# A change to a kernel

A Trainium2 kernel in raw Bass. Each change is traced through the code before it is run; then its result is given, and at the end why.

## The inputs

From the reference program:

~~~python
kernel_name = 'mk_xattn_ffn_d1_seqx_r4_ab06d1'
~~~

The reference program's inputs, by name, type and shape:

~~~text
x: float32 [4, 1024, 256]
ctx_1024: float32 [4, 64, 256]
mask_Bx1xSxS2_ik1: int32 [4, 1, 1024, 64]
L0_xattn_Wq: float32 [256, 256]
L0_xattn_bq: float32 [256]
L0_xattn_Wk: float32 [256, 16]
L0_xattn_bk: float32 [16]
L0_xattn_Wv: float32 [256, 16]
L0_xattn_bv: float32 [16]
L0_xattn_Wo: float32 [256, 256]
L0_xattn_bo: float32 [256]
L0_ffn_mix_kernel: float32 [3, 256]
L0_ffn_W1: float32 [9, 256, 64]
L0_ffn_b1: float32 [9, 64]
L0_ffn_W2: float32 [9, 64, 256]
L0_ffn_b2: float32 [9, 256]
L0_ffn_Wo1: float32 [256, 64]
L0_ffn_bo1: float32 [64]
L0_ffn_Wo2: float32 [64, 9]
L0_ffn_bo2: float32 [9]
L0_ffn_gamma: float32 [256]
L0_ffn_beta: float32 [256]
~~~

## The kernel

This version passes the check below. Parts that the changes do not touch are left out, as marked.

~~~python
from contextlib import ExitStack
import numpy as np
import concourse.bass as bass
from concourse import mybir
F32 = mybir.dt.float32
F32R = mybir.dt.float32r
BF16 = mybir.dt.bfloat16
I32 = mybir.dt.int32
ALU = mybir.AluOpType
ACT = mybir.ActivationFunctionType
AX = mybir.AxisListType
P = 128
B, S, D = 4, 1024, 256
SK = 64
H, DK = 16, 16
NPATH, DM = 9, 64
CH = 512
NJ = S // CH
NT = CH // P
KD = D // P
NPAIR = H // 2
NM = 5
EPS = 1e-5
# ... lines 24 to 62 left out
def layer_program(nc, x, ctx, mask, Wq, bq, Wk, bk, Wv, bv, Wo, bo, mixk, W1, b1, W2, b2,
                  Wo1, bo1, Wo2, bo2, gamma, beta, consts, out):
    with ExitStack() as stack:
        def sb(name, shape, dt=F32):
            return stack.enter_context(nc.sbuf_tensor(name, shape, dt))
        def sem(name):
            return stack.enter_context(nc.semaphore(name))
# ... lines 70 to 72 left out
        wqh, wql = sb("wqh", [P, KD, D], F32R), sb("wql", [P, KD, D], F32R)
        w1h, w1l = sb("w1h", [P, KD, NM * P], F32R), sb("w1l", [P, KD, NM * P], F32R)
        w2h, w2l = sb("w2h", [P, NM, D], F32R), sb("w2l", [P, NM, D], F32R)
        wo = sb("wo", [P, KD, D])
        wo2 = sb("wo2", [P, NPATH])
# ... lines 78 to 80 left out
        bqs = sb("bqs", [P, KD])
        bks = sb("bks", [P, 1])
        bvs = sb("bvs", [P, DK])
        bos, gms, bts = sb("bos", [P, D]), sb("gms", [P, D]), sb("bts", [P, D])
        b1s = sb("b1s", [P, NM])
        bo2s = sb("bo2s", [P, NPATH])
# ... lines 87 to 90 left out
        krep = sb("krep", [P, B, SK])
        vall = sb("vall", [P, B, DK])
        kmx = sb("kmx", [P, 4 * SK], F32R)
# ... lines 94 to 100 stand in the diff
        mb = sb("mb", [P, NT, 2, SK], BF16)
        mT = sb("mT", [P, NJ, CH], BF16)
        ln1 = ln_buffers("1")
        ln2 = ln_buffers("2")
        ln3 = ln_buffers("3")
        xh1 = sb("xh1", [P, NT, D])
        xTh, xTl = sb("xTh", [P, KD, CH], F32R), sb("xTl", [P, KD, CH], F32R)
        q = sb("q", [P, KD, CH])
        qr = sb("qr", [P, KD, CH], F32R)
        mx = sb("mx", [P, NT, H])
        nm = sb("nm", [P, NT, 4, 2 * H], BF16)
        nmT = sb("nmT", [P, CH], BF16)
        e = sb("e", [P, NPAIR, CH])
        ctx_in = e[0:SK, 0:2, :].rearrange("p a (b d) -> p (a b) d", d=D)
# ... lines 115 to 117 left out
        osb = sb("osb", [P, KD, CH])
        x1 = sb("x1", [P, NJ, NT, D])
        xh2 = sb("xh2", [P, NJ, NT, D])
# ... lines 121 to 124 left out
        hs = sb("hs", [P, NM, CH])
# ... lines 126 to 130 left out
        w1_32 = hs_flat[:, 0:KD * NM * P].rearrange("p (c n) -> p c n", c=KD)
        w2_32 = hs_flat[:, KD * NM * P:KD * NM * P + NM * D].rearrange("p (m n) -> p m n", m=NM)
# ... lines 133 to 135 left out
        oh = sb("oh", [P, NT, DM], BF16)
        x1b = sb("x1b", [P, NJ, NT, D])
        xh2f = sb("xh2f", [P, NT, D])
        y = sb("y", [P, NT, D])
        bc32 = y[:, 0, :].rearrange("p (c n) -> p c n", c=KD)
        ps = stack.enter_context(nc.psum_tensor("ps", [P, 8, CH], F32))
        ident = cst[:, C_ID:C_ID + P]
        ident_b = cst[:, C_IB:C_IB + P // 2].bitcast(BF16)
        mask_ident = cst[:, C_MI:C_MI + CH // 2].bitcast(BF16)
        max_rows = cst[:, C_SM:C_SM + 2 * SK].bitcast(BF16)
        def bf16_bank(bank):
            return ps[:, bank, 0:CH // 2].bitcast(BF16)
# ... lines 148 to 153 left out
        s_bc32, s_bcr = sem("spread_constants_loaded"), sem("spread_constants_rounded")
        s_init = sem("memsets_done")
        s_wqh, s_wql, s_w1h, s_w1l = sem("wq_hi"), sem("wq_lo"), sem("w1_hi"), sem("w1_lo")
# ... lines 157 to 167 stand in the diff
        s_mTp, s_mT = sem("maskT_in_psum"), sem("maskT_copied")
        s_xTp, s_xTh, s_xTl = sem("xT_in_psum"), sem("xT_hi"), sem("xT_lo")
        s_qp, s_q, s_qr = sem("q_in_psum"), sem("q_copied"), sem("q_rounded")
        s_sn, s_mx = sem("scores_for_max"), sem("max_taken")
# ... lines 172 to 178 left out
        s_x2p, s_x2T = sem("x2T_in_psum"), sem("x2T_copied")
        s_early1, s_early2, s_early, s_earlyh = sem("early_one_term"), sem("early_two_terms"), sem("early_mixed"), sem("early_hi")
# ... lines 181 to 193 left out
        def at(b, per_row, n):
            return b * per_row + n
# ... lines 196 to 198 left out
        SPREAD_BANKS = (0, 1, 4, 5)
        def quarter(g):
            return slice(32 * g, 32 * g + 32)
# ... lines 202 to 208 stand in the diff
        LAST_GROUPS = ((0, 1), (2,), (3,))
        BEFORE_TAIL = NJ * (B - 1)
        TAIL_LN = (ln3, ln2)
        NFA, NFV, NU = NM, NM + 3, 2 * NM + 3
        class Path:
            def __init__(self, filled, read_by_act, read_by_dve, hi_done, lo_done):
                self.s_f, self.s_fa, self.s_fv, self.s_hh, self.s_hl = filled, read_by_act, read_by_dve, hi_done, lo_done
            def filled(self, b, j, use):
                return self.count(b, j, NU, self.uses.index(use) + 1)
            def read_by_act(self, b, j, n):
                return self.count(b, j, NFA, n)
            def read_by_dve(self, b, j, n):
                return self.first + self.count(b, j, NFV, n)
        class Usual(Path):
# ... lines 223 to 226 left out
            def count(self, b, j, per, n):
                return at(b, NJ * per, j * per + n)
# ... lines 229 to 243 left out
        class Last(Path):
            uses = ["h4", "h0", "h1", "gate", "h2", "h3", "rep0", "rep1", "rep2", "rep3", "rep4", "w2a", "w2b", "w2c"]
            banks = {"h4": 4, "h0": 0, "h1": 1, "h2": 2, "h3": 3, "gate": 5, "rep0": 0, "rep1": 1, "rep2": 2, "rep3": 3,
# ... lines 247 to 249 left out
            def count(self, b, j, per, n):
                return n
# ... lines 252 to 265 left out
        usual, last = Usual(s_f, s_fa, s_fv, s_hh, s_hl), Last(s_lf, s_lfa, s_lfv, s_lhh, s_lhl)
# ... lines 267 to 272 left out
        def _(sp):
# ... lines 274 to 279 left out
            def next_inputs(b, j):
# ... lines 281 to 284 left out
                sp.dma_start(xin[:, j], xr[:, b + 1, j]).then_inc(s_x[j], 16)
# ... lines 286 to 331 left out
        def _(pe):
# ... lines 333 to 361 left out
            def mask_transposed(b, j, mask_bank):
                pe.wait_ge(s_mb, at(b, NJ, j + 1))
                if mask_bank == 2:
                    pe.wait_ge(s_mx, at(b, NJ * NT, j * NT))
# ... lines 366 to 370 left out
            def t1(b, j, bank, mask_bank=2):
# ... lines 372 to 380 left out
                pe.wait_ge(s_qr, at(b, NJ, j))
                for c in range(KD):
                    if bank == 0:
                        pe.wait_ge(s_x2T, at(b, NJ * KD, (j - 2) * KD + c + 1))
                    for k in range(NT):
                        mm = nc.tensor.transpose(ps[:, bank + c, k * P:(k + 1) * P], xh1[:, k, c * P:(c + 1) * P], ident)
# ... lines 387 to 389 left out
            def wq(b, j, bank, first_f=False):
# ... lines 391 to 393 left out
                elif bank == 0:
                    pe.wait_ge(s_x2T, at(b, NJ * KD, (j - 1) * KD))
                for m in range(KD):
                    ms = slice(m * P, (m + 1) * P)
                    two_pass(ps[:, bank + m, :], (lambda k: wqh[:, k, ms], lambda k: wql[:, k, ms]), lambda k: xTh[:, k, :])
                    third_pass(ps[:, bank + m, :], lambda k: wqh[:, k, ms], lambda k: xTl[:, k, :]).then_inc(s_qp, 1)
            def scores_for_max(b, j, k, banks):
                if k == 0:
# ... lines 402 to 417 stand in the diff
                for m in range(KD):
                    for a in range(2):
                        r = half_rows(a)
                        mm = nc.tensor.matmul(ps[:, bank + a, m * 256:(m + 1) * 256], qr[r, m, ks], kmx[r, :],
                                              start=False, stop=(m == KD - 1))
                mm.then_inc(s_sn, 1)
# ... lines 424 to 430 left out
            def scores_transposed(b, j, t, front):
                if t == 0:
# ... lines 433 to 438 left out
                    pe.wait_ge(s_mx, at(b, NJ * NT, (j + 1) * NT))
                for g in range(4):
                    if t and g % 2 == 0:
                        pe.wait_ge(s_e, at(b, NJ * 4, j * 4 + g // 2 + 1))
                    nc.tensor.matmul(ps[:, 2 + g, :], kst[quarter(g), :], q[quarter(g), t, :], start=True, stop=False)
                for g in (0, 2, 1, 3):
                    r = half_rows(g // 2)
                    nc.tensor.matmul(ps[:, 2 + g, :], mask_ident[r, 0:P], mT[r, j, :], start=False, stop=False)
                if t == 0:
                    pe.wait_ge(s_nT, at(b, NJ, j + 1))
                for g in range(4):
                    nc.tensor.matmul(ps[:, 2 + g, :], max_rows[quarter(g), t * P:(t + 1) * P], nmT[quarter(g), :],
                                     start=False, stop=True).then_inc(s_st, 1)
            def pv(b, j, front, f):
                pe.wait_ge(s_km, at(b, 3, 3))
                if front and f:
# ... lines 455 to 466 stand in the diff
                                              e[:, p, k * P:(k + 1) * P], start=(p == 0), stop=(p == NPAIR - 1))
                mm.then_inc(s_dn, 1)
            def spread(b, j):
                pe.wait_ge(s_rd, at(b, NJ, j + 1))
                pe.wait_ge(s_osb, at(b, NJ, j + 1))
                for c in range(KD):
                    for k in range(NT):
                        mm = nc.tensor.matmul(ps[:, SPREAD_BANKS[k], c * P:(c + 1) * P], bc[quarter(k), c, :],
                                              rDs[quarter(k), :], start=True, stop=True)
                mm.then_inc(s_bc, 1)
            def project_out(b, j, tiles):
                pe.wait_ge(s_oT, at(b, 2 * NJ, 2 * j + tiles[0] // 2 + 1))
                for k in tiles:
                    for c in range(KD):
                        mm = nc.tensor.matmul(ps[:, k // 2, (k % 2) * D:(k % 2 + 1) * D], osb[:, c, k * P:(k + 1) * P],
# ... lines 482 to 490 left out
            def take_slot(b, j, use, L):
                if L is last:
                    if use == "h4":
                        pe.wait_ge(s_x2T, at(b, NJ * KD, NJ * KD))
# ... lines 495 to 515 left out
            def w1(b, j, m, L=usual):
# ... lines 517 to 521 left out
                third_pass(o, lambda k: w1h[:, k, ms], lambda k: xml[:, k, js]).then_inc(L.s_f, 1)
# ... lines 523 to 544 left out
            def w2_product(b, j, k, terms, L=usual):
# ... lines 546 to 551 left out
                for m in range(NM):
                    r = rows_of(m)
                    if terms == "hi":
                        if k == 0:
                            pe.wait_ge(L.s_hh, L.count(b, j, NM, m + 1))
                        nc.tensor.matmul(o, L.hi(m, r)[:, ks], w2h[0:r, m, :], start=(m == 0), stop=False)
                        nc.tensor.matmul(o, L.hi(m, r)[:, ks], w2l[0:r, m, :], start=False, stop=False)
                    else:
                        if k == 0:
                            pe.wait_ge(L.s_hl, L.first + L.count(b, j, NM, m + 1))
                        mm = nc.tensor.matmul(o, L.lo(m, r)[:, ks], w2h[0:r, m, :], start=False, stop=(m == NM - 1))
                if k == L.w2[group][-1] and terms == "lo":
                    mm.then_inc(L.s_f, 1)
            def w2_tiles(b, j, tiles, L=usual):
                for k in tiles:
                    w2_product(b, j, k, "hi", L)
                    w2_product(b, j, k, "lo", L)
            def step(n, front, f, after, late=None):
                banks = banks_for_max(n, f)
# ... lines 571 to 576 stand in the diff
                    scores_transposed(*n, 1, front)
                if f:
                    w1(*f, 0)
                    w1(*f, 4)
                if n and not late:
                    scores_transposed(*n, 1, front)
                if front and not late and n != (0, 0):
                    wq(*front, fb)
                if not n:
                    values()
# ... lines 587 to 599 stand in the diff
                    t1(*after, 6, 1)
                if n:
                    spread(*n)
                if f:
                    rep(*f, 1)
                    if front:
                        scores_for_max(*front, 0, banks)
# ... lines 607 to 613 stand in the diff
                    wq(*after, fb)
                if n:
                    project_out(*n, (0, 1))
                if f:
                    rep(*f, 3)
                    if front:
                        scores_for_max(*front, 2, banks)
# ... lines 621 to 623 left out
                if f and front:
                    scores_for_max(*front, 3, banks)
                if f and front:
                    w2_tiles(*f, (0, 1, 2, 3))
                elif f:
# ... lines 629 to 685 left out
        def _(act):
# ... lines 687 to 698 left out
            def split_ffn_weights():
                act.wait_ge(s_wf, 16 * WF_LOADS)
                nc.scalar.activation(w1h[:, :, :], w1_32, ACT.Copy).then_inc(s_w1h, 1)
                nc.scalar.activation(w2h[:, 0:4, :], w2_32[:, 0:4, :], ACT.Copy)
                r = DM + NPATH
                nc.scalar.activation(w2h[0:r, 4, :], w2_32[0:r, 4, :], ACT.Copy).then_inc(s_w2h, 1)
# ... lines 705 to 707 left out
            def copies_t1(b, j, bank, first=False, mask_bank=2):
# ... lines 709 to 711 left out
                act.wait_ge(s_qp, at(b, NJ * KD, j * KD))
                for c in range(KD):
                    act.wait_ge(s_xTp, at(b, NJ * KD, j * KD + c + 1))
                    nc.scalar.activation(xTh[:, c, :], ps[:, bank + c, :], ACT.Copy).then_inc(s_xTh, 1)
                if first:
                    mask_copy(b, j, mask_bank)
            def q_copy(b, j, bank):
                if (b, j) == (0, 0):
                    act.wait_ge(s_bq, 16)
                act.wait_ge(s_st, at(b, NJ * NPAIR, j * NPAIR))
# ... lines 722 to 727 stand in the diff
                nc.scalar.activation(nmT[:, :], bf16_bank(bank), ACT.Copy).then_inc(s_nT, 1)
            def softmax_exp(b, j, half):
                act.wait_ge(s_dn, at(b, NJ, j))
                for i in (2 * half, 2 * half + 1):
                    act.wait_ge(s_st, at(b, NJ * NPAIR, j * NPAIR + 2 * i + 2))
                    bank = 2 + 2 * (i % 2)
                    nc.scalar.activation(e[:, 2 * i:2 * i + 2, :], ps[:, bank:bank + 2, :], ACT.Exp).then_inc(s_e, 1)
            def pv_copy(b, j):
                act.wait_ge(s_o, at(b, NJ, j + 1))
                act.wait_ge(s_wo, at(b, 2 * NJ, 2 * j))
                nc.scalar.activation(osb[:, :, :], ps[:, 0:2, :], ACT.Copy).then_inc(s_osb, 1)
            def copy_t2(b, j, bank=0):
                act.wait_ge(s_xm, at(b, NJ * KD, 0))
                for c in range(KD):
                    act.wait_ge(s_x2p, at(b, NJ * KD, j * KD + c + 1))
                    nc.scalar.activation(x2T[:, c, 1 + j * CH:1 + (j + 1) * CH], ps[:, bank + c, :], ACT.Copy).then_inc(s_x2T, 1)
            def layernorm1_apply(b, j):
                act.wait_ge(s_xTp, at(b, NJ * KD, j * KD))
                act.wait_ge(s_ln1b, at(b, NJ, j + 1))
                for k in range(NT // 2 if (b, j) == (0, 0) else NT):
                    a = nc.scalar.activation(xh1[:, k, :], xin[:, j, k, :], ACT.Identity,
                                             bias=ln1[5][:, k:k + 1], scale=ln1[7][:, k:k + 1])
                a.then_inc(s_ln1, 1)
            def layernorm2_apply(b, j):
                act.wait_ge(s_ln2b, at(b, NJ, j + 1))
                for k in range(NT):
                    a = nc.scalar.activation(xh2[:, j, k, :], x1[:, j, k, :], ACT.Identity,
                                             bias=ln2[5][:, k:k + 1], scale=ln2[7][:, k:k + 1])
                a.then_inc(s_ln2, 1)
            def mixed_hi(b, j):
                for c in range(KD):
                    act.wait_ge(s_xm, at(b, NJ * KD, j * KD + c + 1))
                    nc.scalar.activation(xmh[:, c, j * CH:(j + 1) * CH], xm[:, c, :], ACT.Copy).then_inc(s_xmh, 1)
            def early_mixed_hi(b):
                for c in range(KD):
                    act.wait_ge(s_early, at(b, KD, c + 1))
                    nc.scalar.activation(xmh[:, c, 0:CH - 1], xm[:, c, 0:CH - 1], ACT.Copy).then_inc(s_earlyh, 1)
            def hidden(b, j, m, L=usual):
                act.wait_ge(L.s_f, L.filled(b, j, f"h{m}"))
                bank = L.bank(j, f"h{m}")
                if L is not last and m == 0:
                    act.wait_ge(s_hl, 1 + at(b, NJ * NM, j * NM))
                if m == 4:
                    if L is last:
                        act.wait_ge(s_dn, at(b, NJ, NJ))
                        act.wait_ge(s_f, usual.filled(b, 0, "gate"))
                    nc.scalar.activation(thT[DM:, :], ps[DM:, bank, :], ACT.Tanh, bias=b1s[DM:, 4:5]).then_inc(s_th, 1)
                    nc.scalar.activation(L.h(4, slice(0, DM)), ps[0:DM, bank, :], ACT.Identity,
                                         bias=b1s[0:DM, 4:5]).then_inc(L.s_fa, 1)
                else:
                    nc.scalar.activation(L.h(m), ps[:, bank, :], ACT.Identity, bias=b1s[:, m:m + 1]).then_inc(L.s_fa, 1)
            def keep_xh2(b, j):
                act.wait_ge(s_yg, 1 + at(b, NJ, j))
                nc.scalar.activation(xh2f[:, :, :], xh2[:, j], ACT.Copy).then_inc(s_xh2f, 1)
            def selected_hi(b, j, m, L=usual):
                act.wait_ge(L.s_fv, L.read_by_dve(b, j, m + 2))
# ... lines 784 to 804 stand in the diff
                    if front:
                        q_copy(*front, 0 if f else 6)
                if f:
# ... lines 808 to 816 left out
                if f:
                    hidden(*f, 2)
                    hidden(*f, 3)
                    keep_xh2(*f)
                    for m in range(NM):
# ... lines 822 to 827 stand in the diff
                    copies_t1(*after, 6, False, 1)
                if f:
                    layernorm2_apply(*n)
# ... lines 831 to 846 left out
            act.wait_ge(s_w1l, 1)
            act.wait_ge(s_w2l, 1)
            act.wait_ge(s_ones, 1)
# ... lines 850 to 874 left out
            for i, half in enumerate(HALVES):
                act.wait_ge(s_tb, i + 1)
                for k in half:
                    a = nc.scalar.activation(xh2f[:, k, :], xh2f[:, k, :], ACT.Identity,
                                             bias=ln3[5][:, k:k + 1], scale=ln3[7][:, k:k + 1])
                a.then_inc(s_tn, 1)
        @block.vector
        def _(dve):
# ... lines 883 to 896 left out
            def keys():
                dve.wait_ge(s_setup_pe, 2)
                v.tensor_scalar(krep[:, :, :], ps[:, 4, 0:B * SK].rearrange("p (b s) -> p b s", b=B), bks[:, 0:1],
                                float(DK) ** -0.5, ALU.add, ALU.mult).then_inc(s_setup_v, 1)
            def values():
                dve.wait_ge(s_setup_pe, 3)
                v.tensor_tensor(vall[:, :, :], ps[:, 1, 0:B * DK].rearrange("p (b d) -> p b d", b=B),
                                bvs[:, :].rearrange("p (b d) -> p b d", b=1).broadcast_to([P, B, DK]),
                                ALU.add).then_inc(s_setup_v, 1)
            def wq_lo():
                dve.wait_ge(s_wqh, 1)
                v.tensor_tensor(wql[:, :, :], wq32, wqh[:, :, :].bitcast(F32), ALU.subtract).then_inc(s_wql, 1)
            def first_layernorm1_upper():
                dve.wait_ge(s_ln1b, 1)
                for k in range(NT // 2, NT):
                    a = v.tensor_scalar(xh1[:, k, :], xin[:, 0, k, :], ln1[7][:, k:k + 1], ln1[5][:, k:k + 1], ALU.mult, ALU.add)
                a.then_inc(s_ln1d, 1)
            def layernorm2_apply(b, j):
                dve.wait_ge(s_ln2b, at(b, NJ, j + 1))
# ... lines 916 to 931 stand in the diff
                    a = v.scalar_tensor_tensor(out=x(k), in0=x(k), scalar=TAIL_LN[i // 2][3][:, k:k + 1], in1=gms[:, :],
                                               op0=ALU.subtract, op1=ALU.mult)
                a.then_inc(s_lyg, 1)
            def plus_x1(dst, x, x1_beta, i):
# ... lines 936 to 938 left out
                for k in HALVES[i % 2]:
                    a = v.scalar_tensor_tensor(out=dst[:, k, :], in0=x(k), scalar=TAIL_LN[i // 2][7][:, k:k + 1],
                                               in1=x1_beta[:, k, :], op0=ALU.mult, op1=ALU.add)
                return a
            def row_stats(src, ln, tiles):
                for k in tiles:
                    a = v.bn_stats(ln[0][:, k].rearrange("p a c -> p (a c)"), src(k))
# ... lines 946 to 963 stand in the diff
            def normalise(dst, src, ln, s_r, s_done, count, tiles=range(NT)):
                dve.wait_ge(s_r, count)
                for k in tiles:
                    a = v.tensor_scalar(dst(k), src(k), ln[3][:, k:k + 1], ln[7][:, k:k + 1], ALU.subtract, ALU.mult)
                a.then_inc(s_done, 1)
# ... lines 969 to 975 stand in the diff
                                0, MASKED, ALU.is_equal, ALU.mult).then_inc(s_mb, 1)
            def x_lo(b, j, bank):
                dve.wait_ge(s_qp, at(b, NJ * KD, j * KD))
                for c in range(KD):
                    dve.wait_ge(s_xTh, at(b, NJ * KD, j * KD + c + 1))
                    a = v.tensor_tensor(xTl[:, c, :], ps[:, bank + c, :], xTh[:, c, :].bitcast(F32), ALU.subtract)
                a.then_inc(s_xTl, 1)
            def q_round(b, j):
                for m in range(KD):
                    dve.wait_ge(s_q, at(b, NJ * KD, j * KD + m + 1))
                    a = v.tensor_copy(qr[:, m, :], q[:, m, :])
# ... lines 987 to 993 stand in the diff
            def split_max(b, j):
                dve.wait_ge(s_mx, at(b, NJ * NT, (j + 1) * NT))
                maxima = mx[:, :, :].rearrange("p k (r h) -> p k r h", r=1).broadcast_to([P, NT, 4, H])
                v.tensor_copy(nm[:, :, :, 0:H], maxima).then_inc(s_nmh, 1)
                dve.wait_ge(s_nmh, at(b, NJ, j + 1))
                v.tensor_tensor(nm[:, :, :, H:2 * H], maxima, nm[:, :, :, 0:H], ALU.subtract).then_inc(s_nm, 1)
            def invert(b, j):
                dve.wait_ge(s_dn, at(b, NJ, j + 1))
                v.reciprocal(rD[:, :], ps[:, 2, 0:P]).then_inc(s_inv, 1)
# ... lines 1003 to 1006 left out
                v.scalar_tensor_tensor(out=rDs[:, :], in0=rDs[:, :].bitcast(F32), scalar=cst[:, C_LO:C_LO + 1], in1=rD[:, :],
                                       op0=ALU.mult, op1=ALU.add).then_inc(s_rd, 1)
            def attn_normalise(b, j):
                dve.wait_ge(s_bc, at(b, NJ, j + 1))
                dve.wait_ge(s_osb, at(b, NJ, j + 1))
                for half in range(2):
                    h, banks = slice(2 * half * P, 2 * (half + 1) * P), slice(SPREAD_BANKS[2 * half], SPREAD_BANKS[2 * half] + 2)
                    o = osb[:, :, h].rearrange("p c (k t) -> p k c t", k=2)
                    v.tensor_tensor(o, o, ps[:, banks, 0:KD * P].rearrange("p k (c t) -> p k c t", c=KD),
                                    ALU.mult).then_inc(s_oT, 1)
            def x1_stats(b, j, half):
# ... lines 1018 to 1021 left out
                v.tensor_tensor(x1[:, j, h, :], ps[:, half, :].rearrange("p (k d) -> p k d", d=D), x1[:, j, h, :],
                                ALU.add).then_inc(s_x1, 1)
# ... lines 1024 to 1033 stand in the diff
                        dve.wait_ge(s_xml, at(b, NJ * KD, 0))
                    else:
                        dve.wait_ge(s_xml, at(b, NJ * KD, (j - 1) * KD + c + 1))
                        dve.wait_ge(s_xmh, at(b, NJ * KD, (j - 1) * KD + c + 1))
                    v.tensor_scalar(xm[:, c, m], x2T[:, c, t:t + last], mks[:, 0, c:c + 1], None, ALU.mult).then_inc(sems[0], 1)
                    dve.wait_ge(sems[0], n)
                    v.scalar_tensor_tensor(out=xm[:, c, m], in0=x2T[:, c, t + 1:t + 1 + last], scalar=mks[:, 1, c:c + 1],
                                           in1=xm[:, c, m], op0=ALU.mult, op1=ALU.add).then_inc(sems[1], 1)
                    dve.wait_ge(sems[1], n)
                    v.scalar_tensor_tensor(out=xm[:, c, m], in0=x2T[:, c, t + 2:t + 2 + last], scalar=mks[:, 2, c:c + 1],
# ... lines 1044 to 1051 stand in the diff
                v.tensor_tensor(edge[:, :, :], x2T[:, :, CH - 1:CH + 2], mks[:, :, :].rearrange("p t c -> p c t"),
                                ALU.mult).then_inc(s_edge, 1)
                dve.wait_ge(s_edge, b + 1)
                v.tensor_reduce(xm[:, :, col], edge[:, :, :], AX.X, ALU.add).then_inc(s_xm, KD)
# ... lines 1056 to 1059 left out
                v.tensor_tensor(xml[:, :, col], xm[:, :, col], xmh[:, :, col].bitcast(F32), ALU.subtract).then_inc(s_xml, KD)
            def mixed_lo(b, j):
                for c in range(KD):
                    dve.wait_ge(s_xmh, at(b, NJ * KD, j * KD + c + 1))
                    js = slice(j * CH, (j + 1) * CH)
                    v.tensor_tensor(xml[:, c, js], xm[:, c, :], xmh[:, c, js].bitcast(F32), ALU.subtract).then_inc(s_xml, 1)
            def argmax(b, j, L=usual):
# ... lines 1067 to 1069 left out
                scores, found = [ps[:, bank, i * NT * NPATH:(i + 1) * NT * NPATH].rearrange("p (k n) -> p k n", n=NPATH)
                                 for i in range(2)]
                v.tensor_tensor(scores, scores, bo2s[:, :].rearrange("p (k n) -> p k n", k=1).broadcast_to([P, NT, NPATH]),
                                ALU.add).then_inc(s_gsum, 1)
# ... lines 1074 to 1081 left out
                v.tensor_tensor(found, found, iota, ALU.mult).then_inc(s_gcand, 1)
# ... lines 1083 to 1085 left out
                v.tensor_tensor(oh[:, :, 0:NPATH], iota, per_tile(gidx), ALU.is_equal).then_inc(s_oh, 1)
            def select(b, j, m, L=usual):
# ... lines 1088 to 1090 left out
                v.tensor_tensor(L.selected(m, r), L.h(m, slice(0, r)), ps[0:r, L.bank(j, f"rep{m}"), :],
                                ALU.mult).then_inc(L.s_fv, 1)
            def last_selected_lo(b, j, m):
                r = rows_of(m)
                dve.wait_ge(s_lhh, m + 1)
                v.tensor_tensor(last.lo(m, r), last.selected(m, r), last.hi(m, r).bitcast(F32), ALU.subtract).then_inc(s_lhl, 1)
            def residual(b, j, group, L=usual):
                c = at(b, NJ, j + 1)
                if group == 0 and L is not last:
                    dve.wait_ge(s_xh2f, c)
                use, tiles = ("w2a", "w2b", "w2c")[group], L.w2[group]
                dve.wait_ge(L.s_f, L.filled(b, j, use))
                k, n = tiles[0], len(tiles)
                product = ps[:, L.bank(j, use), 0:n * D].rearrange("p (k d) -> p k d", d=D)
                x = xh2f[:, k:k + n, :] if L is not last else xh2[:, 1, k:k + n, :]
                v.tensor_tensor(x if L is not last else product, x, product, ALU.add).then_inc(L.s_fv, 1)
            def residual_row_stats(b, j, group, L=usual):
                dve.wait_ge(L.s_fv, L.read_by_dve(b, j, NFV - 1 + group))
                row_stats(L.x, TAIL_LN[L is last], L.w2[group]).then_inc(s_ln3s, 1)
            def residual_stats(b, j, half):
# ... lines 1111 to 1117 stand in the diff
                dve.wait_ge(s_ln3s, 2 * BEFORE_TAIL + stats)
                for k in tiles:
                    a = v.bn_aggr(ln[1][:, k, 0:2], ln[0][:, k].rearrange("p a c -> p (a c)"))
                a.then_inc(s_ln3p, 1)
                dve.wait_ge(s_ln3p, BEFORE_TAIL + i + 1)
                v.tensor_scalar(ln[3][:, t], ln[1][:, t, 0], sign, None, ALU.mult)
                v.tensor_scalar(ln[6][:, t], ln[1][:, t, 1], EPS, None, ALU.add).then_inc(s_ln3v, 1)
            def layernorm3_apply(b, j):
                c = at(b, NJ, j + 1)
                normalise(lambda k: xh2f[:, k, :], lambda k: xh2f[:, k, :], ln3, s_ln3r, s_ln3, c)
            def step(n, front, f, after, late=None):
# ... lines 1129 to 1146 stand in the diff
                if f:
                    argmax(*f)
# ... lines 1149 to 1155 stand in the diff
                    x_lo(*after, 6)
                if n:
                    attn_normalise(*n)
                if f:
                    select(*f, 1)
                    select(*f, 2)
                    if front:
                        take_max(*front, 0, banks)
                        take_max(*front, 1, banks)
                    select(*f, 3)
                    select(*f, 4)
                    if front:
                        take_max(*front, 2, banks)
                    if n:
                        x1_stats(*n, 0)
                        x1_stats(*n, 1)
                    if front:
# ... lines 1173 to 1182 stand in the diff
                if f:
                    residual(*f, 0)
# ... lines 1185 to 1198 left out
                elif n and front:
# ... lines 1200 to 1222 left out
            v.memset(e[DM:, 4, :], 1.0).then_inc(s_lones, 1)
# ... lines 1224 to 1242 left out
            plus_x1(last_y, last.x, x1[:, 1], 2).then_inc(s_lyo, 1)
            times_gamma(last.x, 3)
            plus_x1(last_y, last.x, x1[:, 1], 3).then_inc(s_lyo, 1)
        @block.gpsimd
        def _(pool):
# ... lines 1248 to 1253 left out
            def operands(b):
                pool.wait_ge(s_st, at(b, NJ * NPAIR, 0))
                g.tensor_tensor(kmx[:, :].rearrange("p (h s) -> p h s", h=4), krep[:, bass.ds(b, 1), :].broadcast_to([P, 4, SK]),
                                cst[:, C_D4:C_D4 + 4 * SK].rearrange("p (h s) -> p h s", h=4), ALU.mult).then_inc(s_km, 1)
                g.tensor_tensor(kst[:, :].rearrange("p (h s) -> p h s", h=2), krep[:, bass.ds(b, 1), :].broadcast_to([P, 2, SK]),
                                cst[:, C_D2:C_D2 + 2 * SK].rearrange("p (h s) -> p h s", h=2), ALU.mult).then_inc(s_km, 1)
            def value_operand(b):
# ... lines 1261 to 1263 left out
                g.tensor_tensor(vd[:, :].rearrange("p (h d) -> p h d", h=2), vall[:, bass.ds(b, 1), :].broadcast_to([P, 2, DK]),
                                cst[:, C_VM:C_VM + 32].rearrange("p (h d) -> p h d", h=2), ALU.mult).then_inc(s_km, 1)
            def rstd(ln, s_v, s_r, c):
                pool.wait_ge(s_v, c)
                g.tensor_tensor(ln[7][:, :], ln[6][:, :], halfneg[:, :], ALU.pow).then_inc(s_r, 1)
            def rstd1(b, j):
                c = at(b, NJ, j + 1)
                rstd(ln1, s_ln1v, s_ln1r, c)
                pool.wait_ge(s_ln1r, c)
                g.tensor_tensor(ln1[5][:, :], ln1[3][:, :], ln1[7][:, :], ALU.mult).then_inc(s_ln1b, 1)
            def rstd2(b, j):
                c = at(b, NJ, j + 1)
# ... lines 1276 to 1281 stand in the diff
                pool.wait_ge(s_x[j], at(b, 16, 16))
                for k in range(NT):
                    a = g.tensor_tensor(x1[:, j, k], xin[:, j, k], bos[:, :], ALU.add)
                a.then_inc(s_xb, 1)
            def last_x1_beta():
                pool.wait_ge(s_ln2, B * NJ)
                for k in range(NT):
                    a = g.tensor_tensor(x1[:, 1, k], x1[:, 1, k], bts[:, :], ALU.add)
                a.then_inc(s_lx1b, 1)
            def add_beta(b, j):
                pool.wait_ge(s_yo, at(b, NJ, j))
                for k in range(NT):
                    a = g.tensor_tensor(x1b[:, j, k], x1[:, j, k], bts[:, :], ALU.add)
                a.then_inc(s_x1b, 1)
            def mixed_lo(b, j):
                for c in range(KD):
                    pool.wait_ge(s_xmh, at(b, NJ * KD, j * KD + c + 1))
                    js = slice(j * CH, (j + 1) * CH)
                    g.tensor_tensor(xml[:, c, js], xm[:, c, :], xmh[:, c, js].bitcast(F32), ALU.subtract).then_inc(s_xml, 1)
            def early_mixed_lo(b):
                for c in range(KD):
                    pool.wait_ge(s_earlyh, at(b, KD, c + 1))
                    js = slice(0, CH - 1)
                    g.tensor_tensor(xml[:, c, js], xm[:, c, js], xmh[:, c, js].bitcast(F32), ALU.subtract).then_inc(s_earlyl, 1)
# ... lines 1306 to 1317 left out
            def tail_rstd(i):
                t = slice(HALVES[i % 2][0], HALVES[i % 2][-1] + 1)
                pool.wait_ge(s_ln3v, BEFORE_TAIL + i + 1)
                g.tensor_tensor(TAIL_LN[i // 2][7][:, t], TAIL_LN[i // 2][6][:, t], halfneg[:, t], ALU.pow).then_inc(s_ln3r, 1)
            def tail_bias(i):
                t = slice(HALVES[i][0], HALVES[i][-1] + 1)
                pool.wait_ge(s_ln3r, BEFORE_TAIL + i + 1)
                g.tensor_tensor(ln3[5][:, t], ln3[3][:, t], ln3[7][:, t], ALU.mult).then_inc(s_tb, 1)
# ... lines 1326 to 1337 left out
            def selected_lo(b, j, m, L=usual):
                pool.wait_ge(L.s_hh, L.count(b, j, NM, m + 1))
                r = rows_of(m)
                g.tensor_tensor(L.lo(m, r), L.selected(m, r), L.hi(m, r).bitcast(F32), ALU.subtract).then_inc(L.s_hl, 1)
            def step(n, front, f, after, next_f):
# ... lines 1343 to 1360 left out
                        pool.wait_ge(s_wo_in, 32)
                    add_bo(*front, next_f)
# ... lines 1363 to 1370 stand in the diff
                    rstd(ln3, s_ln3v, s_ln3r, at(f[0], NJ, f[1] + 1))
                if f:
# ... lines 1373 to 1419 left out
~~~

## The check

Each version is built for the chip and then run in the instruction-level simulator with its race detector on. The run must end, and the outputs must be finite and agree with the reference within bounds. A version can fail by a data race, a semaphore race, a deadlock, NaN or inf, wrong values, a read of memory that it has not written, or a refusal by the build. The simulator fills memory that was never written with NaN and refuses most reads of bytes that still belong to an earlier tile.

## Change 1, to the kernel above

~~~diff
--- before.py
+++ after.py
@@ -94,7 +94,7 @@
         kst = sb("kst", [P, 2 * SK])
         vd = sb("vd", [P, 2 * DK])
         def ln_buffers(n):
-            return (sb(f"st{n}", [P, NT, 2, 3]), sb(f"su{n}", [P, NT, 3]), sb(f"dm{n}", [P, NT]), sb(f"mu{n}", [P, NT]),
+            return (sb(f"st{n}", [P, NT, 2, 3]), sb(f"su{n}", [P, NT, 2]), sb(f"dm{n}", [P, NT]), sb(f"mu{n}", [P, NT]),
                     sb(f"va{n}", [P, NT]), sb(f"vb{n}", [P, NT]), sb(f"ve{n}", [P, NT]), sb(f"rs{n}", [P, NT]))
         xin = sb("xin", [P, NJ, NT, D])
         min_ = sb("min_", [P, NJ, NT, SK], I32)
@@ -157,11 +157,11 @@
         s_w2h, s_w2l, s_ones = sem("w2_hi"), sem("w2_lo"), sem("b2_selector_ones")
         s_setup_pe, s_setup_v = sem("setup_products"), sem("setup_copies")
         s_km = sem("score_operands_built")
-        s_ln1s, s_ln1h, s_ln1p = sem("ln1_stats"), sem("ln1_halves"), sem("ln1_var_parts")
+        s_ln1s, s_ln1p = sem("ln1_stats"), sem("ln1_mean_and_var")
         s_ln1v, s_ln1r, s_ln1b, s_ln1 = sem("ln1_var"), sem("ln1_rstd"), sem("ln1_bias"), sem("ln1_done")
-        s_ln2s, s_ln2h, s_ln2p = sem("ln2_stats"), sem("ln2_halves"), sem("ln2_var_parts")
+        s_ln2s, s_ln2p = sem("ln2_stats"), sem("ln2_mean_and_var")
         s_ln2v, s_ln2r, s_ln2b, s_ln2 = sem("ln2_var"), sem("ln2_rstd"), sem("ln2_bias"), sem("ln2_done")
-        s_ln3s, s_ln3h, s_ln3p = sem("ln3_stats"), sem("ln3_halves"), sem("ln3_var_parts")
+        s_ln3s, s_ln3p = sem("ln3_stats"), sem("ln3_mean_and_var")
         s_ln3v, s_ln3r, s_ln3 = sem("ln3_var"), sem("ln3_rstd"), sem("ln3_done")
         s_ln1d = sem("first_ln1_upper_tiles")
         s_mb, s_xb = sem("mask_bias"), sem("x_plus_bo")
@@ -202,7 +202,7 @@
         def half_rows(a):
             return slice(64 * a, 64 * a + 64)
         def banks_for_max(n, f):
-            return (6, 2) if n and not f else (2, 4)
+            return (2, 4, 2, 4) if f or not n else ((0, 0, 6, 6) if n == (0, 0) else (0, 6, 6, 2))
         def row_broadcast(vec, n, parts=P):
             return vec.rearrange("(o n) -> o n", o=1).broadcast_to([parts, n])
         HALVES = ((0, 1), (2, 3))
@@ -402,16 +402,19 @@
                     pe.wait_ge(s_qr, at(b, NJ, j + 1))
                     pe.wait_ge(s_km, at(b, 3, 1))
                     pe.wait_ge(s_mT, at(b, NJ, j + 1))
-                if banks[k % 2] == 2 and k < 2:
+                bank = banks[k]
+                if bank in banks[:k]:
+                    taken = k - banks[:k][::-1].index(bank)
+                    pe.wait_ge(s_mx, at(b, NJ * NT, j * NT + taken))
+                elif bank == 0 and b:
+                    pe.wait_ge(s_x2T, KD)
+                elif bank == 2:
                     pe.wait_ge(s_rd, at(b, NJ, j))
-                if banks[k % 2] == 4 and k < 2:
+                elif bank == 4:
                     pe.wait_ge(s_oT, at(b, 2 * NJ, 2 * j))
-                if banks[k % 2] == 6 and k < 2:
+                elif bank == 6:
                     pe.wait_ge(s_q, at(b, NJ * KD, (j + 1) * KD))
-                if k >= 2:
-                    pe.wait_ge(s_mx, at(b, NJ * NT, j * NT + k - 1))
                 ks = slice(k * P, (k + 1) * P)
-                bank = banks[k % 2]
                 for a in range(2):
                     r = half_rows(a)
                     nc.tensor.matmul(ps[:, bank + a, :], mT[r, j, ks], mask_ident[r, :], start=True, stop=False)
@@ -455,12 +458,15 @@
                     pe.wait_ge(s_q, at(b, NJ * KD, (j + 2) * KD))
                 else:
                     pe.wait_ge(s_x2T, at(b, NJ * KD, j * KD))
+                if front and not f:
+                    pe.wait_ge(s_mx, at(front[0], NJ * NT, front[1] * NT) + banks_for_max((b, j), f).count(0))
                 for half in range(2):
                     pe.wait_ge(s_e, at(b, NJ * 4, j * 4 + 2 * half + 2))
                     for p in range(4):
                         mm = nc.tensor.matmul(ps[32 * p:32 * p + 32, half, :], vd[:, :], e[:, 4 * half + p, :],
                                               start=True, stop=True)
                 mm.then_inc(s_o, 1)
+            def denominators(b, j):
                 for p in range(NPAIR):
                     for k in range(NT):
                         mm = nc.tensor.matmul(ps[32 * k:32 * k + 32, 2, 0:P], cst[:, C_E + 32 * p:C_E + 32 * p + 32],
@@ -571,6 +577,8 @@
                 fb = 0 if f else 6
                 if n:
                     scores_transposed(*n, 0, front)
+                if n == (0, 0):
+                    scores_for_max(*front, 0, banks)
                 if late:
                     wq(*front, fb, f)
                     t2(*late, 6 if f else 0)
@@ -587,13 +595,27 @@
                 if f:
                     w1(*f, 1)
                     gate(*f)
+                if n == (0, 0):
+                    scores_for_max(*front, 1, banks)
+                elif n and not f:
+                    scores_for_max(*front, 0, banks)
                 if n:
                     pv(*n, front, f)
+                if n == (0, 0):
+                    scores_for_max(*front, 2, banks)
+                elif n and not f:
+                    scores_for_max(*front, 1, banks)
+                if n:
+                    denominators(*n)
+                if n == (0, 0):
+                    scores_for_max(*front, 3, banks)
+                elif n and not f:
+                    scores_for_max(*front, 2, banks)
                 if f:
                     rep(*f, 0)
                     w1(*f, 2)
                     w1(*f, 3)
-                elif front:
+                elif not n:
                     scores_for_max(*front, 0, banks)
                     scores_for_max(*front, 1, banks)
                 if not n:
@@ -607,7 +629,9 @@
                     rep(*f, 2)
                     if front:
                         scores_for_max(*front, 1, banks)
-                elif front:
+                elif n and n != (0, 0):
+                    scores_for_max(*front, 3, banks)
+                elif not n:
                     scores_for_max(*front, 2, banks)
                     scores_for_max(*front, 3, banks)
                 if not n:
@@ -722,6 +746,12 @@
                 for m in range(KD):
                     act.wait_ge(s_qp, at(b, NJ * KD, j * KD + m + 1))
                     nc.scalar.activation(q[:, m, :], ps[:, bank + m, :], ACT.Identity, bias=bqs[:, m:m + 1]).then_inc(s_q, 1)
+            def q_round(b, j, bank):
+                act.wait_ge(s_sn, at(b, NJ * NT, j * NT))
+                for m in range(KD):
+                    act.wait_ge(s_qp, at(b, NJ * KD, j * KD + m + 1))
+                    a = nc.scalar.activation(qr[:, m, :], ps[:, bank + m, :], ACT.Identity, bias=bqs[:, m:m + 1])
+                a.then_inc(s_qr, 1)
             def maxima(b, j, bank):
                 act.wait_ge(s_nTp, at(b, NJ, j + 1))
                 act.wait_ge(s_st, at(b, NJ * NPAIR, j * NPAIR))
@@ -784,21 +814,23 @@
                 r = rows_of(m)
                 nc.scalar.activation(L.hi(m, r), L.selected(m, r), ACT.Copy).then_inc(L.s_hh, 1)
             def step(n, front, f, after, late=None):
+                if n == (0, 0):
+                    q_round(*front, 6)
                 if n:
                     softmax_exp(*n, 0)
                 if late and f:
                     copy_t2(*late, 6)
                     softmax_exp(*n, 1)
-                    q_copy(*front, 0)
                 elif late:
+                    q_round(*front, 6)
                     copy_t2(*late)
                     softmax_exp(*n, 1)
                     q_copy(*front, 6)
                 if f:
                     hidden(*f, 0)
                     hidden(*f, 4)
-                if n and n == (0, 0):
-                    split_ffn_weights()
+                if late and f:
+                    q_copy(*front, 0)
                 if not late:
                     if n:
                         softmax_exp(*n, 1)
@@ -822,6 +854,8 @@
                         selected_hi(*f, m)
                 if after and not f:
                     layernorm1_apply(*after)
+                if n == (0, 0):
+                    split_ffn_weights()
                 if late and not f:
                     early_mixed_hi(n[0])
                 if not n:
@@ -916,16 +950,6 @@
                 for k in range(NT):
                     a = v.tensor_scalar(xh2[:, j, k, :], x1[:, j, k, :], ln2[7][:, k:k + 1], ln2[5][:, k:k + 1], ALU.mult, ALU.add)
                 a.then_inc(s_ln2, 1)
-            def ffn_weights_lo():
-                dve.wait_ge(s_w1h, 1)
-                v.tensor_tensor(w1l[:, :, :], w1_32, w1h[:, :, :].bitcast(F32), ALU.subtract).then_inc(s_w1l, 1)
-                dve.wait_ge(s_w2h, 1)
-                v.tensor_tensor(w2l[:, 0:4, :], w2_32[:, 0:4, :], w2h[:, 0:4, :].bitcast(F32), ALU.subtract)
-                r = DM + NPATH
-                v.tensor_tensor(w2l[0:r, 4, :], w2_32[0:r, 4, :], w2h[0:r, 4, :].bitcast(F32),
-                                ALU.subtract).then_inc(s_w2l, 1)
-                dve.wait_ge(s_w2l, 1)
-                v.memset(hs[DM:, 4, :], 1.0).then_inc(s_ones, 1)
             def times_gamma(x, i):
                 dve.wait_ge(s_ln3v, BEFORE_TAIL + i + 1)
                 for k in HALVES[i % 2]:
@@ -946,18 +970,14 @@
                 return a
             def variance(ln, sems, count, stats_count, sign=1.0, tiles=range(NT)):
                 t = slice(tiles[0], tiles[-1] + 1)
-                st = ln[0][:, t]
-                su, dm, mu, va, vb, ve = [buffer[:, t] for buffer in ln[1:7]]
-                s_stats, s_halves, s_parts, s_var = sems
+                s_stats, s_parts, s_var = sems
                 dve.wait_ge(s_stats, stats_count)
-                v.tensor_tensor(su, st[:, :, 0, :], st[:, :, 1, :], ALU.add)
-                v.tensor_tensor(dm, st[:, :, 0, 1], st[:, :, 1, 1], ALU.subtract).then_inc(s_halves, 1)
-                dve.wait_ge(s_halves, count)
-                v.tensor_scalar(mu, su[:, :, 1], 0.5 * sign, None, ALU.mult)
-                v.tensor_scalar(va, su[:, :, 2], 1.0 / D, EPS, ALU.mult, ALU.add)
-                v.scalar_tensor_tensor(out=vb, in0=dm, scalar=0.25, in1=dm, op0=ALU.mult, op1=ALU.mult).then_inc(s_parts, 1)
+                for k in tiles:
+                    a = v.bn_aggr(ln[1][:, k, :], ln[0][:, k].rearrange("p a c -> p (a c)"))
+                a.then_inc(s_parts, 1)
                 dve.wait_ge(s_parts, count)
-                v.tensor_tensor(ve, va, vb, ALU.add).then_inc(s_var, 1)
+                v.tensor_scalar(ln[3][:, t], ln[1][:, t, 0], sign, None, ALU.mult)
+                v.tensor_scalar(ln[6][:, t], ln[1][:, t, 1], EPS, None, ALU.add).then_inc(s_var, 1)
             def stats(src, ln, sems, count, sign=1.0):
                 row_stats(src, ln, range(NT)).then_inc(sems[0], 1)
                 variance(ln, sems, count, count, sign)
@@ -969,7 +989,7 @@
             def layernorm1_stats(b, j):
                 c = at(b, NJ, j + 1)
                 dve.wait_ge(s_x[j], at(b, 16, 16))
-                stats(lambda k: xin[:, j, k, :], ln1, (s_ln1s, s_ln1h, s_ln1p, s_ln1v), c, -1.0)
+                stats(lambda k: xin[:, j, k, :], ln1, (s_ln1s, s_ln1p, s_ln1v), c, -1.0)
                 dve.wait_ge(s_m[j], at(b, 16, 16))
                 dve.wait_ge(s_mTp, at(b, NJ, j))
                 v.tensor_scalar(mb[:, :, :, :], min_[:, j].rearrange("p k (a s) -> p k a s", a=1).broadcast_to([P, NT, 2, SK]),
@@ -987,7 +1007,7 @@
                 a.then_inc(s_qr, 1)
             def take_max(b, j, k, banks):
                 dve.wait_ge(s_sn, at(b, NJ * NT, j * NT + k + 1))
-                bank = banks[k % 2]
+                bank = banks[k]
                 v.tensor_reduce(mx[:, k, :].rearrange("p (a h) -> p a h", a=2),
                                 ps[:, bank:bank + 2, :].rearrange("p a (h s) -> p a h s", s=SK),
                                 AX.X, ALU.max).then_inc(s_mx, 1)
@@ -1024,10 +1044,10 @@
                 dve.wait_ge(s_x1, at(b, 2 * NJ, 2 * j + half + 1))
                 row_stats(lambda k: x1[:, j, k, :], ln2, (2 * half, 2 * half + 1)).then_inc(s_ln2s, 1)
                 if half:
-                    variance(ln2, (s_ln2s, s_ln2h, s_ln2p, s_ln2v), c, 2 * c, -1.0)
-            def mix(b, j, last, sems):
-                dve.wait_ge(s_x2T, at(b, NJ * KD, (j + 1) * KD))
-                for c in range(KD):
+                    variance(ln2, (s_ln2s, s_ln2p, s_ln2v), c, 2 * c, -1.0)
+            def mix(b, j, last, sems, columns=range(KD)):
+                for c in columns:
+                    dve.wait_ge(s_x2T, at(b, NJ * KD, j * KD + c + 1))
                     n = at(b, KD, c + 1)
                     t, m = j * CH, slice(0, last)
                     if j == 0:
@@ -1044,8 +1064,8 @@
                                            in1=xm[:, c, m], op0=ALU.mult, op1=ALU.add).then_inc(sems[2], 1)
             def second_mix(b):
                 mix(b, 1, CH, (s_mix1, s_mix2, s_xm))
-            def early_mix(b):
-                mix(b, 0, CH - 1, (s_early1, s_early2, s_early))
+            def early_mix(b, columns=range(KD)):
+                mix(b, 0, CH - 1, (s_early1, s_early2, s_early), columns)
             def last_column(b):
                 col = slice(CH - 1, CH)
                 dve.wait_ge(s_x2T, at(b, NJ * KD, NJ * KD))
@@ -1111,7 +1131,7 @@
                 c = at(b, NJ, j + 1)
                 residual_row_stats(b, j, half)
                 if half:
-                    variance(ln3, (s_ln3s, s_ln3h, s_ln3p, s_ln3v), c, 2 * c)
+                    variance(ln3, (s_ln3s, s_ln3p, s_ln3v), c, 2 * c)
             def tail_variance(i, stats, sign=1.0):
                 ln, tiles = TAIL_LN[i // 2], HALVES[i % 2]
                 t = slice(tiles[0], tiles[-1] + 1)
@@ -1129,18 +1149,23 @@
                 banks = banks_for_max(n, f)
                 if after:
                     layernorm1_stats(*after)
-                if n and n == (0, 0):
-                    ffn_weights_lo()
                 if late and f:
                     last_column(late[0])
                 elif late:
                     dve.wait_ge(s_wf, 16 * WF_LOADS)
-                    early_mix(late[0])
+                    early_mix(late[0], (0,))
+                    take_max(*front, 0, banks)
+                    early_mix(late[0], (1,))
+                    take_max(*front, 1, banks)
+                elif n == (0, 0):
+                    take_max(*front, 0, banks)
+                    take_max(*front, 1, banks)
+                    take_max(*front, 2, banks)
                 if f and f[1] == 0:
                     second_mix(f[0])
                 if f and n[1] == NJ - 1:
                     early_mix(n[0])
-                if front:
+                if front and (f or not n):
                     q_round(*front)
                 if not n:
                     values()
@@ -1149,7 +1174,7 @@
                     select(*f, 0)
                 if n:
                     invert(*n)
-                if front and not f:
+                if not n:
                     take_max(*front, 0, banks)
                     take_max(*front, 1, banks)
                 if not n:
@@ -1173,10 +1198,10 @@
                         take_max(*front, 3, banks)
                         split_max(*front)
                 else:
-                    if front:
+                    if n != (0, 0):
                         take_max(*front, 2, banks)
-                        take_max(*front, 3, banks)
-                        split_max(*front)
+                    take_max(*front, 3, banks)
+                    split_max(*front)
                     if n:
                         x1_stats(*n, 0)
                         x1_stats(*n, 1)
@@ -1276,6 +1301,18 @@
                 rstd(ln2, s_ln2v, s_ln2r, c)
                 pool.wait_ge(s_ln2r, c)
                 g.tensor_tensor(ln2[5][:, :], ln2[3][:, :], ln2[7][:, :], ALU.mult).then_inc(s_ln2b, 1)
+            def ffn_weights_lo():
+                pool.wait_ge(s_w1h, 1)
+                g.tensor_tensor(w1l[:, :, :], w1_32, w1h[:, :, :].bitcast(F32), ALU.subtract).then_inc(s_w1l, 1)
+            def ffn_second_weights_lo():
+                pool.wait_ge(s_w2h, 1)
+                g.tensor_tensor(w2l[:, 0:4, :], w2_32[:, 0:4, :], w2h[:, 0:4, :].bitcast(F32), ALU.subtract)
+                r = DM + NPATH
+                g.tensor_tensor(w2l[0:r, 4, :], w2_32[0:r, 4, :], w2h[0:r, 4, :].bitcast(F32),
+                                ALU.subtract).then_inc(s_w2l, 1)
+                pool.wait_ge(s_w2l, 1)
+                g.memset(hs[DM:, 4, :], 1.0).then_inc(s_ones, 1)
+                pool.wait_ge(s_ones, 1)
             def add_bo(b, j, f):
                 if f:
                     pool.wait_ge(s_x1b, at(f[0], NJ, f[1] + 1))
@@ -1363,8 +1400,12 @@
                 if f:
                     for m in range(NM):
                         selected_lo(*f, m)
+                if n == (0, 0):
+                    ffn_weights_lo()
                 if n:
                     rstd2(*n)
+                if n == (0, 0):
+                    ffn_second_weights_lo()
                 if not front and f:
                     last_x1_beta()
                 if f:
~~~

### Trace

1. The diff, hunk by hunk.
 - `ln_buffers`: su goes from [P,NT,3] to [P,NT,2].
 - Semaphores: `s_ln1h`, `s_ln2h` and `s_ln3h` go.
 - `banks_for_max` returns four banks: (2,4,2,4), (0,0,6,6) or (0,6,6,2).
 - `scores_for_max`: bank reuse waits are recomputed, with a bank-0 wait on `s_x2T`.
 - `pv` gains an `s_mx` wait, and `denominators` (bank 2) is split off.
 - PE `step`: max scores move among `pv` and `denominators`.
 - ACT: new `q_round` into qr; `q_copy` moves behind `hidden` 0 and 4; `split_ffn_weights` moves late.
 - DVE: `ffn_weights_lo` is removed, `variance` uses `bn_aggr`, `mix` takes columns, and `take_max` moves.
 - Pool: `ffn_weights_lo` and `ffn_second_weights_lo` are added.

2. Variance. `v.bn_aggr(ln[1][:, k, :], ...)` writes two elements into a two-wide row. `tail_variance` already used `ln[1][:, k, 0:2]` on the same six-wide stats, so the operands are legal. Readers wait `s_parts >= count`, then take columns 0 and 1. All three callers pass three-tuples. One `s_ln3p` increment per call gives 6 before the tail, which matches BEFORE_TAIL = 2*3. ln[3] gets sign*mean and ln[6] gets var+EPS, as the rstd operands need. The old code wrote ln[3] behind no foreign wait that is now lost. Closed.

3. Bank arithmetic for (2,4,2,4). At k=2, banks[:2] reversed is (4,2), index 1, so taken=1 and `s_mx` waits base+1. At k=3 the reversed prefix is (2,4,2), index of 4 is 1, and taken=2. Both equal the old k-1. At k=0 and k=1 the old `s_rd` and `s_oT` waits stand. Closed.

4. Step n=(0,0), front=(0,1), banks (0,0,6,6). k=0 waits `s_qr>=2`, `s_km>=1`, `s_mT>=2`, and nothing for bank 0 since b is 0. Who last used banks 0 and 1? The mask of (0,1) sat in bank 1 (`t1(*after, 6, 1)`), and its copy is `s_mT`. `values()` on DVE read bank 1, and DVE's `split_max` follows it; PE's preceding `scores_transposed` waits `s_nT`, which follows `split_max`. So both uses of bank 1 are ordered, and the same `s_nT` wait covers the copy of (0,0)'s maxima out of bank 0.
 k=1: taken=1, `s_mx>=5`. `pv` overwrites banks 0 and 1 after `s_mx >= 4+2 = 6`. k=2 on bank 6 waits `s_q>=4`, so ACT's read of q is over. k=3: taken=3, `s_mx>=7`.

5. Does this step stall? DVE issues takes 0, 1, 2 first. Take 2 needs k=2, which needs `pv` and `s_q`; those need ACT's `softmax_exp` and `q_copy`, neither of which needs DVE's `invert`. PE `denominators` precedes k=3, then DVE `invert` runs, and take 3 runs in the `else` block (take 2 is skipped there by `n != (0, 0)`). DVE's first work, `layernorm1_stats((1,0))`, waits only for the inputs and `s_mTp>=2`. No cycle.

6. Step n=(0,1), front=(1,0), banks (0,6,6,2). PE runs `wq` into banks 6 and 7, `t2` into 0 and 1, and the second transposed scores. k=0 on bank 0 waits `s_x2T>=2`, which is both copies of (0,0). `pv` waits `s_mx >= 8+1 = 9`. k=1 on bank 6 waits `s_q>=6`; ACT reaches `q_copy` after `softmax_exp(n,1)`, whose inputs are already issued. k=2: taken=2, `s_mx>=10`. k=3 on bank 2 waits `s_rd>=2`, the (0,1) reciprocal, so `invert` has read bank 2. DVE takes 0 and 1 sit around `early_mix`, whose columns wait `s_x2T` 1 and 2; takes 2 and 3 follow `attn_normalise`. `kmx` is rebuilt after `s_st>=16`, already reached by PE's order. Closed.

7. `denominators` writes bank 2. `pv` waits for all four `s_e`, so ACT has finished banks 2 to 5 before it. In overlapped steps it follows `pv` directly, as before.

8. qr changes writer: DVE for (0,0), ACT for (0,1) and (1,0), then DVE. ACT waits `s_sn` 4 and 8, so PE has read the former contents; DVE's later write follows its own `take_max` of the former tile. `s_qr` increments are thereby ordered. F32R output from ACT matches `xTh`.
 Does `s_qr` still stand for "q copied"? It no longer does on these two tiles. Readers of q, `scores_transposed` of (0,1) and (1,0), come after PE's own `s_q>=4` and `s_q>=6` waits in step 4 and step 6. Closed.

9. `t1((1,0))` reuses bank 6 after (0,0)'s take 3, where the old pattern's bank 6 ended with take 2. Old PE waits at k=3 covered only two takes, so another wait had to guard take 2. `mask_transposed` with bank 2 waits `s_mx >= at(1,8,0) = 8`, which covers all of them. Its place relative to the transposes is in left-out lines, so this stays unproved rather than faulty.

10. Overlapped steps: `q_copy(*front, 0)` now follows `hidden` 0 and 4. Could PE need q copied before `w1(f,0)` or `w1(f,4)`? Banks 2 to 5 hold transposed scores and 0 and 1 hold q, leaving 6 and 7 for h0 and h4; `pv`'s `s_q` wait comes later. DVE `q_round` precedes `argmax`, which needs the gate, itself behind h4. No cycle shows; `take_slot`'s lines are left out.

11. FFN weights. ACT splits after `layernorm1_apply(after)`, which needs stats from DVE's first work and `s_xTp>=4`. Pool waits `s_w1h`, runs `rstd2`, then waits `s_w2h`. ACT's split needs no `rstd2`, so nothing closes a loop. The memset of hs[64:,4,:] covers flat columns 2048 to 2559, which are w2_32's m=3 and m=4. ACT's reads end at `s_w2h`, Pool's at `s_w2l`. The Trainium skill's GPSIMD page says Pool instructions do not order different cores; here each core touches its own partitions and a wait stands between. No operand is in PSUM. Later hs writers on ACT wait `s_w1l`, `s_w2l`, `s_ones`. Closed.

12. `mix` per column: j=0 reads columns 0 to 512 of its own c; columns 1 to 512 are written by the copy behind that c's `s_x2T` increment, and column 0 by DVE's memset at the start. j=1 needs 2+c+1, which includes j=0. Closed.

13. No printed line yields a fault. The riskiest new access is PE overwriting bank 6 after the moved maxima; within the steps it is closed by `pe.wait_ge(s_mx, at(b, NJ * NT, j * NT + taken))`, and across them most plausibly by the `s_mx` wait in `mask_transposed`. If it failed, a race on bank 6 would come first. The forecast is a pass.

Verdict before the run: it passes the check (chance of passing: 76 in 100).

### Result

The version passed the check. It also gave the right result on a Trainium2 chip.

## Why change 1 passed

A near version failed with a data race:

~~~text
PsumBankConflict: PSUM bank conflict (core 0): PE WRITE(ps) and the earlier Activation READ(ps) both use PSUM bank 1, partitions 0-31, and nothing orders them: the earlier instruction is Activation instruction #50 and engine PE is only synchronized with Activation instructions through #49.
Prior Instruction I-3015 : ACT Activation wait:S[x2T_in_psum]>=2 out=[dt.float32@x2T_set+1027:[[2052, 128], [1, 512]]] in=[dt.float32@ps_set+512:[[4096, 128], [1, 512]], 0, 1, 0] func=ActivationFunctionType.Copy  update:S[x2T_copied]++1
[cut]
~~~

From that version to this one:

~~~diff
--- before.py
+++ after.py
@@ -407,6 +407,6 @@
                     taken = k - banks[:k][::-1].index(bank)
                     pe.wait_ge(s_mx, at(b, NJ * NT, j * NT + taken))
-                elif bank == 0:
-                    pe.wait_ge(s_x2T, at(b, NJ * KD, j * KD) // 2 - 1)
+                elif bank == 0 and b:
+                    pe.wait_ge(s_x2T, KD)
                 elif bank == 2:
                     pe.wait_ge(s_rd, at(b, NJ, j))
~~~

The easiest place to break was `scores_for_max` for front (1,0) in the step with n=(0,1), where `banks_for_max` gives (0, 6, 6, 2). At k=0, PE writes banks 0 and 1, because the loop stores to `ps[:, bank + a, ...]` for a = 0 and 1. Both banks were just filled by the second transpose of (0,0) and are read by ACT's `copy_t2(*late)`. That copy reads `ps[:, bank + c, :]` and increments `s_x2T` once for each c, so two increments are needed.

The line that holds is `pe.wait_ge(s_x2T, KD)`, a wait for 2. The near version's expression `at(b, NJ * KD, j * KD) // 2 - 1` gives 4 // 2 - 1 = 1 at b=1, j=0. That covers the bank 0 copy and leaves bank 1 open.

The message shows this pair. The ACT read starts at ps element 512, which is bank 1, its output starts at x2T element 1027 = 1026 + 1, which is c=1 of chunk 0, and PE is synchronized only through #49, one short of #50.

For front (0,1) the near expression gave 0, and the new version has no wait there; b is 0.

The deciding rule is that two engines may not touch the same 32-partition quadrant of one bank unordered. It comes from the message and from the Trainium skill's PSUM page, which calls such an overlap a hardware error.

The trace in hindsight. The forecast was right. Step 6 decided it: its `s_x2T>=2`, "both copies of (0,0)", is the exact count the near version missed by one. Step 13 instead named bank 6 as the riskiest access.

Step 9 says "(0,0)'s take 3"; the bank 6 maxima of that step belong to tile (0,1), the front. Step 11 says "each core touches its own partitions"; the memset starts at partition 64, so its cores are counted from there and differ from those of the subtractions. The wait on `s_w2l` closes that, since completion needs all eight cores.

Steps 9 and 10 rested on left-out lines: where the mask transpose stands, and which banks h0 and h4 use. The pass shows only that neither makes a fault in the simulator, and the correct chip run agrees.

To carry over. When a matmul is moved onto banks that another engine still drains with one increment per bank, count the increments for every bank it writes, including `bank + a`, and evaluate the wait's number for each step that reaches it.
